# A change to a kernel

A Trainium2 kernel in raw Bass. Each change is traced through the code before it is run; then its result is given, and at the end why.

## The inputs

From the reference program:

~~~python
kernel_name = 'mk_xattn_ffn_d2_seqx_r4_5405a5'
~~~

The reference program's inputs, by name, type and shape:

~~~text
x: float32 [16, 100, 512]
ctx_512: float32 [16, 361, 128]
L0_xattn_Wq: float32 [2048, 512]
L0_xattn_w_kc_q: float32 [16, 128, 384]
L0_xattn_w_kc_kv: float32 [16, 128, 128]
L0_xattn_W_qr: float32 [16, 384, 64]
L0_xattn_W_kr: float32 [16, 128, 64]
L0_xattn_Wo: float32 [512, 2048]
L0_ffn_w_gate_up: float32 [4096, 512]
L0_ffn_w_proj: float32 [512, 2048]
L1_xattn_Wq: float32 [512, 512]
L1_xattn_Wkv_expand: float32 [1024, 128]
L1_xattn_Wout: float32 [512, 512]
L1_ffn_gate_weight: float32 [32, 512]
L1_ffn_gate_up_proj: float32 [32, 384, 512]
L1_ffn_down_proj: float32 [32, 512, 192]
L1_ffn_layer_alpha: float32 []
~~~

## The kernel

This version passes the check below. Parts that the changes do not touch are left out, as marked.

~~~python
from contextlib import ExitStack
import numpy as np
import concourse.bass as bass
from concourse import mybir
ALU = mybir.AluOpType
ACT = mybir.ActivationFunctionType
AX = mybir.AxisListType.X
F32 = mybir.dt.float32
F16 = mybir.dt.float16
BF16 = mybir.dt.bfloat16
P = 128
BATCH, SEQ, DIM = 16, 100, 512
# ... lines 13 to 17 left out
KEYS, DC = 361, 128
# ... lines 19 to 25 left out
NEXP, INTER, TOPK, TAU = 32, 192, 8, 0.05
# ... lines 27 to 31 left out
    def __init__(self, core, name, per=1, depth=0):
# ... lines 33 to 35 left out
    def after(self, n, part=None):
# ... lines 37 to 40 left out
    def __init__(self, core, name, slots, per, depth=0):
# ... lines 42 to 98 left out
    def __init__(self, core, ctx, tag, group, banks=2):
        self.core, self.group, self.tag = core, group, tag
# ... lines 101 to 192 left out
def prepare(core, w):
    nc = core.nc
    core.gate = (w["gateT"], w["alpha"])
# ... lines 196 to 210 left out
    with ExitStack() as ctx:
# ... lines 212 to 217 left out
        parts = core.sb(ctx, "kv_parts_sb", [P, 2, 4, 3, DC], F16)
# ... lines 219 to 236 left out
        with nc.Block() as block:
            @block.sync
            def _(sp):
# ... lines 240 to 243 left out
                def save_context(b, p):
                    sp.wait_ge(lo.sem, lo.after(b))
                    sp.dma_start(core.kv_parts[b], parts[:, p].rearrange("p q j d -> p (q j d)")
# ... lines 247 to 303 left out
            def _(pe):
# ... lines 305 to 330 left out
                for ring in (lat_turned, turned):
                    ring.start(pe)
# ... lines 333 to 342 left out
            def _(act):
                def context_hi(i, b, p):
                    act.wait_ge(saved[p].sem, saved[p].room(i))
                    act.wait_ge(roped.sem, roped.after(b))
                    nc.scalar.activation(parts[:, p, 0], r[:, p], ACT.Copy).then_inc(hi.sem, 1)
                    act.wait_ge(turned.sem, turned.after(b))
                    nc.scalar.activation(lat_parts[:, p, 0, :], lat_cols(p), ACT.Copy).then_inc(hi.sem, 1)
                    nc.scalar.activation(parts[:, p, 2], key_cols(p), ACT.Copy).then_inc(hi.sem, 1)
# ... lines 351 to 376 left out
            def _(dve):
                def context_lo(b, p):
                    dve.wait_ge(hi.sem, hi.after(b, 1))
                    nc.vector.tensor_tensor(parts[:, p, 1], r[:, p], parts[:, p, 0], ALU.subtract
# ... lines 381 to 384 left out
                    nc.vector.tensor_tensor(parts[:, p, 3], key_cols(p), parts[:, p, 2], ALU.subtract
# ... lines 386 to 430 left out
        self.nc, self.core, D = core.nc, core, self.D
# ... lines 432 to 482 left out
def attention0(core, w_ternary, ln_next):
# ... lines 484 to 503 left out
    with ExitStack() as ctx:
# ... lines 505 to 533 left out
        with nc.Block() as block:
# ... lines 535 to 560 left out
            def _(pe):
                def queries(c, hp):
# ... lines 563 to 572 left out
                    for j, (w, a, k) in enumerate(terms):
# ... lines 574 to 576 left out
                def against_keys(c, hp):
# ... lines 578 to 586 left out
                    for j, (w, part) in enumerate(terms):
# ... lines 588 to 592 left out
                def scores(c, s, e):
# ... lines 594 to 602 left out
                    for hh in range(2 * e, 2 * e + 2):
                        for j, (a, k) in enumerate(((0, 2), (1, 2), (0, 3))):
# ... lines 605 to 623 left out
                def values(c, s):
# ... lines 625 to 631 left out
                    for j, (u, k, a) in enumerate(terms):
# ... lines 633 to 640 left out
                def output(c, i, first=0, last=HALF):
# ... lines 642 to 648 left out
                    spread_at = {n * HALF // len(units): u for n, u in enumerate(units)}
# ... lines 650 to 728 left out
            def _(act):
# ... lines 730 to 770 left out
                for c in range(NCH):
# ... lines 772 to 808 left out
                    else:
                        for m, units in enumerate(((3, 4, 5), (6, 7, 8), (9, 10, 11), ())):
# ... lines 811 to 929 left out
        self.core, self.nc, D = core, core.nc, self.D
# ... lines 931 to 1020 left out
    core.split_gu = nc.dram_tensor("split_gu", [PAIRS, P, KT, 2 * 2 * 2 * INTER], F16, kind="Internal").ap()
    core.split_d = nc.dram_tensor("split_d", [PAIRS, P, 2, 3 * DIM], F16, kind="Internal").ap()
# ... lines 1023 to 1254 left out
class Banks:
    def __init__(self, core, ctx, name, n, order):
        self.ps = core.banks(ctx, name, n)
        self.free = [core.sem(f"{name}{k}_free") for k in range(n)]
        self.place = {use: divmod(k, n) for k, use in enumerate(order)}
# ... lines 1260 to 1310 left out
def attention1(core, ln_all):
# ... lines 1312 to 1314 left out
    core.mask = core.hT_lo[0:SEQ, 0, 0:BATCH * NEXP].rearrange("p (b e) -> p b e", e=NEXP)
# ... lines 1316 to 1331 left out
    core.xtab = nc.dram_tensor("xtab", [ROWS, XCOLS], F32, kind="Internal").ap()
    core.acc = [nc.dram_tensor(f"acc{k}", [ROWS, DIM], F32, kind="Internal").ap() for k in range(2)]
# ... lines 1334 to 1340 left out
    with ExitStack() as ctx:
# ... lines 1342 to 1385 left out
        with nc.Block() as block:
# ... lines 1387 to 1419 left out
            def _(pe):
# ... lines 1421 to 1424 left out
                def sum_up(out, terms):
                    for n, (w, a) in enumerate(terms):
# ... lines 1427 to 1445 left out
                def scores(b):
# ... lines 1447 to 1458 left out
                    for m in range(KT):
                        for i, (a, k) in enumerate(((0, 0), (1, 0), (0, 1))):
# ... lines 1461 to 1474 left out
                def values(b):
# ... lines 1476 to 1479 left out
                    for m in range(KT):
                        for i, (w, a) in enumerate(((0, 0), (0, 1), (1, 0))):
# ... lines 1482 to 1673 left out
            def _(dve):
# ... lines 1675 to 1677 left out
                for n, (out, a, b, scale) in enumerate(((wq, 0, KT, W1_Q), (wkv, 2 * KT, 2 * KT + 2, W1_KV),
# ... lines 1679 to 1879 left out
NB = 4
GU_COLS = KT * 2 * INTER
RING = 2 * GU_COLS + 5 * DIM
# ... lines 1883 to 1887 left out
NX, NACC, NO = 8, 2, 3
class ExpertWeights:
    def __init__(self, core, ctx):
        self.core, self.nc = core, core.nc
        self.ring = core.sb(ctx, "ring", [P, NB * RING], F16)
        self.w_in = Slots(core, "expert_in", NB, per=96)
    def load(self, sp, e):
        core, q, x, r = self.core, e // 2, e % 2, e % NB * RING
        d, h = r + 2 * GU_COLS, P // 2
        sem = self.w_in[e % NB].sem
        main, tail = core.split_d[q][:, :, x * DIM:(x + 1) * DIM], core.split_d[q][x * h:(x + 1) * h, :, 2 * DIM:3 * DIM]
        def pair(rows, col, n):
            return self.ring[rows, d + col * DIM:d + (col + n) * DIM]
        sp.dma_start(self.ring[:, r:d].rearrange("p (k n) -> p k n", k=KT),
                     core.split_gu[q].rearrange("p k (e n) -> p k e n", e=2)[:, :, x, :]).then_inc(sem, 16)
        sp.dma_start(pair(slice(0, P), 0, 2).rearrange("p (h n) -> p h n", h=2), main).then_inc(sem, 16)
        sp.dma_start(pair(slice(0, h), 2, 2).rearrange("p (h n) -> p h n", h=2), tail).then_inc(sem, 16)
        sp.dma_start(pair(slice(h, P), 2, 1), main[0:h, 0, :]).then_inc(sem, 16)
        sp.dma_start(pair(slice(0, h), 4, 1), main[h:P, 0, :]).then_inc(sem, 16)
        sp.dma_start(pair(slice(h, P), 4, 1), tail[:, 0, :]).then_inc(sem, 16)
def route(core, t, ew, ln):
# ... lines 1909 to 1915 left out
    consts = core.sem("route_consts")
    mask = core.mask
    core.slots = core.sb(core.whole, "slot_rows", [P, TABLE], mybir.dt.int32)
    core.sources = core.sb(core.whole, "slot_sources", [P, TABLE], mybir.dt.int32)
    core.xg = core.sb(core.whole, "xg", [P, NX, XCOLS], F32)
    core.tile_tab = core.sb(core.whole, "tile_tab", [1, TABLE // GROUP, 3, GROUP], mybir.dt.int32)
    core.end_tab = core.sb(core.whole, "end_tab", [1, NEXP], mybir.dt.int32)
    core.ident_h = core.sb(core.whole, "ident_h", [P, P], F16)
    with ExitStack() as ctx:
# ... lines 1925 to 1939 left out
        after = core.sb(ctx, "tile_after", [NEXP, TILES], BF16)
# ... lines 1941 to 1946 left out
        listf = core.sb(ctx, "slots_f", [P, 2, TILES], F32)
        rank_ps = core.banks(ctx, "rank_ps", 1)[0]
        cnt_ps = core.banks(ctx, "count_ps", 1)[0]
        list_ps = core.banks(ctx, "list_ps", 1)[0]
        rank = rank_ps[0:SEQ, :].rearrange("p (b e) -> p b e", e=NEXP)
        countT = cnt_ps[0:NEXP, 0:P]
        base_end = cnt_ps[:, P:P + 2 * NEXP]
        end_col = cnt_ps[0:NEXP, 3 * P:3 * P + 1]
        expert_row = cnt_ps[0:1, 2 * P - 64:2 * P - 64 + TILES]
        slot_list = list_ps[:, 0:TILES]
        assert 2 * NEXP <= P - 64 and 2 * P - 64 + TILES <= 3 * P
        def one_hot(out, n, of):
            return nc.vector.tensor_tensor(out, iota8[:, 0:n, :], of.unsqueeze(1).to_broadcast([SEQ, n, TOPK]),
                                           ALU.is_equal)
        with nc.Block() as block:
            @block.sync
            def _(sp):
                for e in range(NB):
                    ew.load(sp, e)
            @block.tensor
            def _(pe):
                pe.wait_ge(consts, 1)
                for b in range(BATCH):
                    last = nc.tensor.matmul(countT, mask[:, b, :], ones[0:SEQ, :], start=(b == 0), stop=(b == BATCH - 1))
                last.then_inc(counted, 1)
                nc.tensor.matmul(rank, core.unseen[:, 0, :], mask[:, :, :], start=True, stop=False,
                                 skip_group_check=True)
                for b in range(BATCH - 1):
                    later = BATCH - 1 - b
                    last = nc.tensor.matmul(rank[:, b + 1:BATCH, :], ones[0:SEQ, 0:SEQ],
                                            mask[:, b:b + 1, :].to_broadcast([SEQ, later, NEXP]),
                                            start=False, stop=(b == BATCH - 2), skip_group_check=True)
                last.then_inc(counted, 1)
                pe.wait_ge(chain, TILES_STEP)
                pe.wait_ge(consts, TRI_MADE)
                nc.tensor.matmul(base_end, cnt_b[:, :], tri[:, :, :].rearrange("p h e -> p (h e)"), start=True, stop=True)
                nc.tensor.matmul(end_col, tri[:, 1, :], cnt_b[:, 0:1], start=True, stop=True).then_inc(based, 1)
                pe.wait_ge(chain, AFTER_STEP)
                nc.tensor.matmul(expert_row, ones[0:NEXP, 0:1], after[:, :], start=True, stop=True).then_inc(placed, 1)
                for b in range(BATCH):
                    pe.wait_ge(rank_hot.sem, rank_hot.after(b))
                    pe.wait_ge(tile_id.sem, tile_id.after(b))
                    for k in range(TOPK):
                        n = b * TOPK + k
                        last = nc.tensor.matmul(slot_list, hot_j[:, b % OH, :, k], hot_id[:, b % OH, k, :],
                                                start=(n == 0), stop=(n == NU - 1))
                    last.then_inc(hot_used.sem, 1)
            @block.scalar
            def _(act):
                nc.scalar.activation(core.ident_h[:, :], core.ident[:, :], ACT.Copy)
                act.wait_ge(consts, ROUTE_CONSTS)
                for b in range(BATCH):
                    act.wait_ge(tile_hot.sem, tile_hot.after(b))
                    if b >= OH:
                        act.wait_ge(hot_used.sem, hot_used.after(b - OH))
                    nc.scalar.activation(hot_id[:, b % OH], hot_q[:, b % OH].rearrange("p n k -> p k n"), ACT.Copy,
                                         scale=token[:, b:b + 1]).then_inc(tile_id.sem, 1)
            @block.gpsimd
            def _(pool):
                n = [0]
                def const(ins):
                    n[0] += 1
                    ins.then_inc(consts, 1)
                const(nc.gpsimd.memset(ones[:, :], 1.0))
                const(nc.gpsimd.tensor_copy(tri[:, 0, :], core.unseen[0:NEXP, 0, 0:NEXP]))
                pool.wait_ge(consts, n[0])
                const(nc.gpsimd.tensor_tensor(tri[:, 1, :], tri[:, 0, :], core.ident_b[0:NEXP, 0:NEXP], ALU.add))
                assert n[0] == TRI_MADE
                const(nc.gpsimd.iota(spread[:, 0, :, :], [[1, 2], [1, NEXP]], base=0, channel_multiplier=0,
                                     allow_small_or_imprecise_dtypes=True))
                const(nc.gpsimd.iota(endT[:, 0:1], [[0, 1]], base=1, channel_multiplier=1,
                                     allow_small_or_imprecise_dtypes=True))
                const(nc.gpsimd.iota(tile_of[:, :], [[1, TILES]], base=0, channel_multiplier=0,
                                     allow_small_or_imprecise_dtypes=True))
                pool.wait_ge(consts, n[0])
                const(nc.gpsimd.tensor_copy(iota8[:, :, :], tile_of[0:SEQ, :].unsqueeze(2).to_broadcast([SEQ, TILES, TOPK])))
                const(nc.gpsimd.memset(tiles[:, :, :], 0.0))
                const(nc.gpsimd.iota(token[:, :], [[SEQ, BATCH]], base=1, channel_multiplier=1,
                                     allow_small_or_imprecise_dtypes=True))
                const(nc.gpsimd.iota(spare[:, :], [[0, 1]], base=TOK + 1, channel_multiplier=1,
                                     allow_small_or_imprecise_dtypes=True))
# ... lines 2028 to 2033 stand in the diff
                def done(ins):
                    n[0] += 1
                    ins.then_inc(chain, 1)
                    dve.wait_ge(chain, n[0])
                def tt(out, a, b, op):
                    done(nc.vector.tensor_tensor(out, a, b, op))
                def ts(out, a, x, y, op0, op1=None):
                    if op1 is None:
                        done(nc.vector.tensor_scalar(out, a, x, None, op0))
                    else:
                        done(nc.vector.tensor_scalar(out, a, x, y, op0, op1))
                dve.wait_ge(counted, 1)
                ts(cnt[:, 0, :], countT, (P - 1) / 2.0, 1.0 / P, ALU.add, ALU.mult)
                ts(cnt[:, 1, :], cnt[:, 0, :], ROUND, None, ALU.add)
                ts(cnt_b[:, :], cnt[:, 1, :], ROUND, 1.0, ALU.subtract, ALU.max)
                assert n[0] == TILES_STEP
                dve.wait_ge(based, 1)
                dve.wait_ge(consts, ROUTE_CONSTS)
                ts(room[:, :], base_end[:, 2 * NEXP - 1:2 * NEXP], -1.0 / NEXP, TILES / NEXP, ALU.mult, ALU.add)
                ts(endT[:, 1:2], endT[:, 0:1], room[0:NEXP, 0:1], ROUND, ALU.mult, ALU.add)
                done(nc.vector.scalar_tensor_tensor(endT[:, 2:3], endT[:, 1:2], ROUND, end_col, ALU.subtract, ALU.add))
                ts(spread[:, 1, :, :], spread[:, 0, :, :], room[:, 0:1], ROUND, ALU.mult, ALU.add)
                done(nc.vector.scalar_tensor_tensor(spread[:, 1, :, :], spread[:, 1, :, :], ROUND,
                                                    base_end.rearrange("p (h e) -> p h e", h=2), ALU.subtract, ALU.add))
                ts(shift[:, :], spread[0:SEQ, 1, 0, :], -float(P), FAR, ALU.mult, ALU.add)
                ts(core.end_tab[:, :], spread[0:1, 1, 1, :], 1.0, None, ALU.add)
                ts(after[:, :], tile_of[0:NEXP, :], endT[:, 2:3], None, ALU.is_ge)
                assert n[0] == AFTER_STEP
                dve.wait_ge(counted, 2)
                tt(sel[:, :, :], shift[:, :].unsqueeze(1).to_broadcast([SEQ, BATCH, NEXP]), rank, ALU.subtract)
                tt(sel[:, :, :], sel[:, :, :], mask[:, :, :], ALU.mult)
                for b in range(BATCH):
                    nc.vector.max(z8[:, b, :], sel[:, b, :]).then_inc(z_top, 1)
                dve.wait_ge(z_top, BATCH)
                ts(pos, z8, -1.0, FAR, ALU.mult, ALU.add)
                ts(q, pos, -(P - 1) / 2.0, 1.0 / P, ALU.add, ALU.mult)
                ts(q, q, ROUND, None, ALU.add)
                ts(q, q, ROUND, None, ALU.subtract)
                ts(q16[:, :, :], q, 0.0, None, ALU.add)
                done(nc.vector.scalar_tensor_tensor(j8, q, -float(P), pos, ALU.mult, ALU.add))
                ts(j16[:, :, :], j8, 0.0, None, ALU.add)
                assert n[0] == PLACE_STEP
                for b in range(BATCH):
                    if b >= OH:
                        dve.wait_ge(tile_id.sem, tile_id.after(b - OH))
                    one_hot(hot_q[:, b % OH], TILES, q16[:, b, :]).then_inc(tile_hot.sem, 1)
                    if b >= OH:
                        dve.wait_ge(hot_used.sem, hot_used.after(b - OH))
                    one_hot(hot_j[:, b % OH], P, j16[:, b, :]).then_inc(rank_hot.sem, 1)
                    if b == 1:
                        dve.wait_ge(placed, 1)
                        e, f, g = (tiles[:, k, 0:TILES] for k in range(3))
                        ts(e, expert_row, NEXP - 1.0, None, ALU.min)
                        ts(f, e, -(NB - 1) / 2.0, 1.0 / NB, ALU.add, ALU.mult)
                        ts(f, f, ROUND, None, ALU.add)
                        ts(f, f, ROUND, None, ALU.subtract)
                        done(nc.vector.scalar_tensor_tensor(g, f, -float(NB), e, ALU.mult, ALU.add))
                        def table(k):
                            return core.tile_tab[:, :, k, :]
                        def grouped(k):
                            return tiles[:, k, :].rearrange("p (a g) -> p a g", g=GROUP)
                        ts(table(0), grouped(2), float(RING), None, ALU.mult)
                        ts(table(1), grouped(0), 1.0, None, ALU.add)
                        ts(table(2), grouped(0), float(DIM), None, ALU.add)
                dve.wait_ge(hot_used.sem, hot_used.after(BATCH - 1))
                ts(listf[:, 1, :], slot_list, 0.0, 2.0 * ROWS, ALU.is_equal, ALU.mult)
                tt(listf[:, 1, :], listf[:, 1, :], slot_list, ALU.add)
                ts(core.sources[:, 0:TILES], listf[:, 1, :], -1.0, None, ALU.add)
                ts(listf[:, 0, :], slot_list, 0.0, spare[:, 0:1], ALU.is_equal, ALU.mult)
                tt(listf[:, 0, :], listf[:, 0, :], slot_list, ALU.add)
                ts(core.slots[:, 0:TILES], listf[:, 0, :], -1.0, None, ALU.add)
ROUTE_CONSTS = 10
TRI_MADE = 3
TILES_STEP = 3
AFTER_STEP = TILES_STEP + 8
PLACE_STEP = AFTER_STEP + 9
def experts(core, t, ew, out):
    nc = core.nc
    x_in = Slots(core, "slots_in", NX, per=16)
    x_turned, x_copied = Steps(core, "x2_turned"), Steps(core, "x2_copied")
# ... lines 2114 to 2122 left out
    with ExitStack() as ctx:
# ... lines 2124 to 2142 left out
        with nc.Block() as block:
            @block.sync
            def _(sp):
                down.start(sp)
                for e in range(NEXP):
                    sp.wait_ge(ew.w_in[e % NB].sem, ew.w_in[e % NB].after(e // NB))
                    sp.sem_inc(w_ready, 1)
                    if e >= 2 and e - 2 + NB < NEXP:
                        end = sp.value_load(core.end_tab[0:1, e - 2:e - 1], min_val=1, max_val=TILES + 1)
                        sp.wait_ge(down.sem, end)
                        ew.load(sp, e - 2 + NB)
# ... lines 2154 to 2157 left out
                    for a in range(NACC):
                        sp.dma_start(total[a][:, piece(k)], flat(core.acc[a][0:TOK, :])[:, piece(k)]
                                     ).then_inc(back[k].sem, 16)
                for k in range(PARTS):
                    sp.wait_ge(summed, k + 1)
                    sp.dma_start(flat(out.rearrange("b s d -> (b s) d"))[:, piece(k)], total[0][:, piece(k)]
                                 ).then_inc(stored, 16)
                sp.wait_ge(stored, 16 * PARTS)
            @block.gpsimd
            def _(pool):
                def gather(i):
                    if i >= NX:
                        pool.wait_ge(x_turned.sem, x_turned.after(i - NX))
                    nc.gpsimd.indirect_dma_start(
                        out=xg[:, i % NX, :], out_offset=None, in_=core.xtab[:, :],
                        in_offset=bass.IndirectOffsetOnAxis(ap=core.sources[:, i:i + 1], axis=0),
                        bounds_check=ROWS - 1, oob_is_err=False).then_inc(x_in[i % NX].sem, 16)
                def scatter(i):
                    pool.wait_ge(weighed.sem, weighed.after(i))
                    if i >= NACC:
                        o = i - NACC
                        pool.wait_ge(put[o % NO].sem, put[o % NO].after(o // NO))
                    nc.gpsimd.indirect_dma_start(
                        out=core.acc[i % NACC][:, :],
                        out_offset=bass.IndirectOffsetOnAxis(ap=core.slots[:, i:i + 1], axis=0),
                        in_=rows[:, i % NO, :], in_offset=None, bounds_check=ROWS - 1, oob_is_err=True,
                        compute_op=ALU.add).then_inc(put[i % NO].sem, 16)
                for i in range(NX):
                    gather(i)
                for i in range(TILES):
                    scatter(i)
                    if i + NX < TILES:
                        gather(i + NX)
            @block.tensor
            def _(pe):
                place = {}
                def turn_x(i):
                    pe.wait_ge(x_in[i % NX].sem, x_in[i % NX].after(i // NX))
                    if i >= 2:
                        pe.wait_ge(x_copied.sem, x_copied.after(i - 2))
                    parts = xg[:, i % NX, 0:DIM].bitcast(F16)
                    for k in range(2 * KT):
                        last = nc.tensor.transpose(half(x_ps[i % 2], 2 * KT)[:, k, :], parts[:, k * P:(k + 1) * P],
                                                   core.ident_h[:, :])
                    last.then_inc(x_turned.sem, 1)
                def ring(i, col, n, parts=P):
                    return ew.ring[0:parts, bass.ds(place[i][0] + col, n)]
                TERMS = [(k, w, a) for k in range(KT) for w, a in ((0, 0), (0, 1), (1, 0))]
                def load_place(i):
                    _, regs = nc.values_load_multi_w_load_instructions(
                        core.tile_tab[0:1, i // GROUP, 0:2, :].rearrange("p k g -> p (k g)"),
                        engines=[mybir.EngineType.PE], min_val=0, max_val=(NB - 1) * RING,
                        skip_runtime_bounds_check_because="made from an expert's number modulo the ring's slots")
                    for g in range(GROUP):
                        place[i + g] = [regs[g], regs[GROUP + g]]
                def check_place(i):
                    place[i][1] = nc.s_assert_within(place[i][1], 1, NEXP)
                def up(i, terms):
                    if terms[0] == TERMS[0]:
                        pe.wait_ge(x_copied.sem, x_copied.after(i))
                        if i >= 2:
                            pe.wait_ge(made.sem, made.after(i - 2))
                        pe.wait_ge(w_ready, place[i][1])
                    for k, w, a in terms:
                        last = nc.tensor.matmul(g_ps[i % 2][:, 0:2 * INTER], xT[:, i % 2, a * KT + k, :],
                                                ring(i, (2 * k + w) * 2 * INTER, 2 * INTER),
                                                start=((k, w, a) == TERMS[0]), stop=((k, w, a) == TERMS[-1]))
                    if terms[-1] == TERMS[-1]:
                        last.then_inc(gu.sem, 1)
                def turn_h(i):
                    pe.wait_ge(h_lo.sem, h_lo.after(i))
                    if i >= 2:
                        pe.wait_ge(h_copied.sem, h_copied.after(i - 2))
                    out_ = half(h_ps[i % 2], 3)
                    both = hc[:, i % 2].rearrange("p h n -> p (h n)")
                    for pair in range(3):
                        last = nc.tensor.transpose(out_[:, pair, :], both[:, pair * P:(pair + 1) * P], core.ident_h[:, :])
                    last.then_inc(h_turned.sem, 1)
                def downs(i):
                    pe.wait_ge(h_copied.sem, h_copied.after(i))
# ... lines 2238 to 2244 stand in the diff
                load_place(0)
                check_place(0)
                turn_x(0)
                for i in range(TILES + 2):
                    if i >= 2:
                        downs(i - 2)
                    if i + 1 < TILES:
                        turn_x(i + 1)
                    if i < TILES:
                        up(i, TERMS[0:6])
                    if 1 <= i < TILES + 1:
                        turn_h(i - 1)
                    if i < TILES:
                        up(i, TERMS[6:9])
                    if i + 1 < TILES:
                        if (i + 1) % GROUP == 0:
                            load_place(i + 1)
                        check_place(i + 1)
                    if i < TILES:
                        up(i, TERMS[9:12])
            @block.scalar
            def _(act):
                col = {}
                def silu(i):
                    act.wait_ge(gu.sem, gu.after(i))
                    if i >= 2:
                        act.wait_ge(made.sem, made.after(i - 2))
                    nc.scalar.activation(sg[:, i % 2, :], g_ps[i % 2][:, 0:INTER], ACT.Silu, scale=1.0 / W2
                                         ).then_inc(gated.sem, 1)
                def high(i):
                    act.wait_ge(made.sem, made.after(i))
                    if i >= 2:
                        act.wait_ge(h_turned.sem, h_turned.after(i - 2))
                    nc.scalar.activation(hc[:, i % 2, 0, :], hf[:, i % 2, :], ACT.Copy).then_inc(h_hi.sem, 1)
                def copy_h(i):
                    act.wait_ge(h_turned.sem, h_turned.after(i))
                    if i >= 2:
                        act.wait_ge(down.sem, down.after(i - 2))
                    nc.scalar.activation(hT[:, i % 2], half(h_ps[i % 2], 3), ACT.Copy).then_inc(h_copied.sem, 1)
                def weigh(i):
                    if i % GROUP == 0:
                        _, regs = nc.values_load_multi_w_load_instructions(
                            core.tile_tab[0:1, i // GROUP, 2, :], engines=[mybir.EngineType.Activation],
                            min_val=0, max_val=DIM + NEXP - 1,
                            skip_runtime_bounds_check_because="made from an expert's number, at most NEXP - 1")
                        for g in range(GROUP):
                            col[i + g] = regs[g]
                    act.wait_ge(down.sem, down.after(i))
                    if i >= NO:
                        act.wait_ge(put[i % NO].sem, put[i % NO].after(i // NO - 1))
                    scale = xg[:, i % NX, bass.ds(col[i], 1)]
                    nc.scalar.activation(rows[:, i % NO, :], d_ps[i % 2][:, :], ACT.Copy, scale=scale
                                         ).then_inc(weighed.sem, 1)
                for i in range(TILES + 2):
                    if i >= 2:
                        weigh(i - 2)
                    if 1 <= i < TILES + 1:
                        copy_h(i - 1)
                    if i < TILES:
                        silu(i)
                        high(i)
            @block.vector
            def _(dve):
                def copy_x(i):
                    dve.wait_ge(x_turned.sem, x_turned.after(i))
                    if i >= 2:
                        dve.wait_ge(gu.sem, gu.after(i - 2))
                    nc.vector.tensor_copy(xT[:, i % 2], half(x_ps[i % 2], 2 * KT)).then_inc(x_copied.sem, 1)
                def product(i):
                    dve.wait_ge(gated.sem, gated.after(i))
                    if i >= 2:
                        dve.wait_ge(h_lo.sem, h_lo.after(i - 2))
                    nc.vector.scalar_tensor_tensor(hf[:, i % 2, :], sg[:, i % 2, :], 1.0 / W2,
                                                   g_ps[i % 2][:, INTER:2 * INTER], ALU.mult, ALU.mult
                                                   ).then_inc(made.sem, 1)
                def low(i):
                    dve.wait_ge(h_hi.sem, h_hi.after(i))
                    nc.vector.tensor_tensor(hc[:, i % 2, 1, :], hf[:, i % 2, :], hc[:, i % 2, 0, :], ALU.subtract
                                            ).then_inc(h_lo.sem, 1)
                copy_x(0)
# ... lines 2325 to 2341 left out
def build(nc, t, out):
    with ExitStack() as whole:
        core = Core(nc, whole)
        core.kv_parts = nc.dram_tensor("kv_parts", [BATCH, P, 4 * 3 * DC], F16, kind="Internal").ap()
        core.lat_parts = nc.dram_tensor("lat_parts", [P, 2, TOK], F16, kind="Internal").ap()
        core.ternary = nc.dram_tensor("ternary", [P, UNITS, DIM], BF16, kind="Internal").ap()
        core.combine = nc.dram_tensor("combine", [NEXP, TOK], F32, kind="Internal").ap()
        core.x_rows = core.sb(whole, "x_rows", [SEQ, BATCH, DIM], F32)
        core.hT_hi = core.sb(whole, "hT_hi", [P, KT, TOK], F16)
        core.hT_lo = core.sb(whole, "hT_lo", [P, KT, TOK], F16)
        core.ident = core.sb(whole, "ident", [P, P], F32)
        core.ident_b = core.sb(whole, "ident_b", [P, P], BF16)
        core.gsum = core.sb(whole, "gsum", [P, P], BF16)
        core.unseen = core.sb(whole, "unseen", [SEQ, 4, SEQ], BF16)
        core.causal = core.sb(whole, "causal", [SEQ, 4, SEQ], BF16)
        core.ones = core.sb(whole, "ones", [P, 1], F32)
        core.made = core.sem("const_made")
        core.descend = core.sb(whole, "descend", [SEQ, NEXP], F32)
# ... lines 2360 to 2379 left out
        core.accT = core.sb(whole, "accT", [P, KT, TOK], F32)
        ew = ExpertWeights(core, whole)
        route(core, t, ew, ln3)
        experts(core, t, ew, out)
# ... lines 2384 to 2421 left out
~~~

## The check

Each version is built for the chip and then run in the instruction-level simulator with its race detector on. The run must end, and the outputs must be finite and agree with the reference within bounds. A version can fail by a data race, a semaphore race, a deadlock, NaN or inf, wrong values, a read of memory that it has not written, or a refusal by the build. The simulator fills memory that was never written with NaN and refuses most reads of bytes that still belong to an earlier tile. The race detector takes semaphore waits and drains, with what follows from them, as order. Queue order serves between TensorE's matmuls and transposes, except in the row-tile case below; on another engine it does not order a compute instruction's write after an earlier compute instruction's read, whatever the distance. It also counts as data races, when nothing orders them, two engines on one PSUM bank and 32-partition quadrant, reads included; two matmuls from different row tiles of one tiling mode into one bank and quadrant; and two Pool instructions in which different Q7 cores both read or both write the same 16 partitions, the cores being counted from each operand's start partition. A wait on an engine's compute instruction covers its earlier compute instructions. Most reads of SBUF or PSUM bytes last written under another tensor's name are refused, padding included.

## Change 1, to the kernel above

~~~diff
--- before.py
+++ after.py
@@ -2028,6 +2028,9 @@
                 assert n[0] == ROUTE_CONSTS
                 nc.gpsimd.memset(core.xg[:, :, :], 0.0).then_inc(consts, 1)
                 pool.wait_ge(consts, ROUTE_CONSTS + 1)
+                below = ew.ring[P // 2:P, :].rearrange("p (n c) -> p n c", n=NB)
+                nc.gpsimd.memset(below[:, :, 2 * GU_COLS + 3 * DIM:2 * GU_COLS + 4 * DIM], 0.0).then_inc(consts, 1)
+                pool.wait_ge(consts, ROUTE_CONSTS + 2)
             @block.vector
             def _(dve):
                 n = [0]
@@ -2238,7 +2241,7 @@
                     if i >= 2:
                         pe.wait_ge(weighed.sem, weighed.after(i - 2))
                     D = 2 * GU_COLS
-                    for n, (pair, col, parts) in enumerate(((0, 0, P), (0, 1, P), (1, 2, P), (1, 3, P // 2), (2, 4, P))):
+                    for n, (pair, col, parts) in enumerate(((0, 0, P), (0, 1, P), (1, 2, P), (1, 3, P), (2, 4, P))):
                         last = nc.tensor.matmul(d_ps[i % 2][:, :], hT[0:parts, i % 2, pair, :],
                                                 ring(i, D + col * DIM, DIM, parts), start=(n == 0), stop=(n == 4))
                     last.then_inc(down.sem, 1)
~~~

### Trace

1. The diff, hunk by hunk.
- Hunk 1, Pool block of `route`: adds a memset of `ew.ring`, partitions 64 to 127, columns `2*GU_COLS + 3*DIM` to `2*GU_COLS + 4*DIM` of each of the NB = 4 slots. It increments `consts`, and a new wait for `ROUTE_CONSTS + 2` follows.
- Hunk 2, `downs` in `experts`: term n = 3 (pair 1, col 3) goes from 64 to 128 partitions, for `hT[0:parts, i % 2, 1, :]` and for `ring(i, D + 3*DIM, DIM, parts)`. The output stays `d_ps[i % 2]`.

2. Shapes. With DIM = 512, KT is taken as 4, which fits `TERMS[9:12]` ending a list of 3·KT terms. GU_COLS = 4·2·192 = 1536 and RING = 3072 + 2560 = 5632. The view `p (n c) -> p n c` gives [64, 4, 5632]. The memset covers c = 4608..5119: ring columns 4608..5119 in slot 0, 10240..10751 in slot 1, 21504..22015 in slot 3, below the width 22528. No allocation is added.

3. Does a DMA of `ew.load` overlap the memset? The sync block runs `ew.load(sp, e)` for e = 0..3 with no wait, so any overlap is unordered. For e = 0, d = 3072:
- gate/up: all rows, 0..3071;
- `pair(slice(0, P), 0, 2)`: all rows, 3072..4095;
- `pair(slice(0, h), 2, 2)`: rows 0..63, 4096..5119;
- `pair(slice(h, P), 2, 1)`: rows 64..127, 4096..4607;
- both `pair(..., 4, 1)`: 5120..5631.

Rows 64..127 at 4608..5119 are written by none of them. Other slots shift by 5632·(e % NB), and the reloads for e = 4..31 repeat the pattern. The region is disjoint from every load, and the zeros last through all experts.

4. Legality and neighbours on Pool. The operand is SBUF, F16, start partition 64, 64 partitions, byte offset 9216. The check counts cores from the operand's start partition, so core 0 writes partitions 64..79 here, while in the `core.xg` memset core 4 writes those partitions. Is that the counted Pool race? `pool.wait_ge(consts, ROUTE_CONSTS + 1)` stands between the two. Only Pool's instructions increment `consts` in the printed code, so 11 needs all ten constants and the `xg` memset complete. The new wait for 12 orders the memset before Pool's later gathers and scatters.

5. Do the waits on `consts` become ambiguous? PE waits for 1 and 3, ACT and DVE wait for 10. The twelfth increment is issued only after Pool has observed 11, so it cannot fill any lower count. Pool's wait for 12 is met by the memset's own increment, so nothing can stall there.

6. Is the memset ordered before PE reads those bytes? For tile 0: the memset completes, Pool passes the wait for 12, and later issues `gather(0)`, which adds 16 to `x_in[0].sem`. `turn_x(0)` opens with `pe.wait_ge(x_in[i % NX].sem, x_in[i % NX].after(i // NX))`, and `downs(0)` comes at loop trip i = 2, after that wait. Every later `downs`, up to `downs(TILES - 1)`, follows it too. The bytes are written under the name `ring`, the name the matmul reads. Earlier users of these bytes lie in earlier blocks; the allocation context is printed (`ExpertWeights(core, whole)`), the block boundary's code is left out.

7. Are the new `hT` rows written and finite? `copy_h` writes all of `hT[:, i % 2]` from `half(h_ps[i % 2], 3)`. `turn_h` transposes three 128-column pieces of `both`, 2·192 = 384 columns: pair 1 holds hi 128..191 in rows 0..63 and lo 0..63 in rows 64..127. Term n = 2 already reads pair 1 over 128 rows, behind `pe.wait_ge(h_copied.sem, h_copied.after(i))`, and `copy_h(i + 2)` waits for `down.after(i)`. The same two waits cover term 3. A non-finite lo value would already poison term 2.

8. Values. Term 3 becomes hi[128:192]·tail (rows 0..63, unchanged) plus lo[0:64]·0. The fp32 sum gains exact zeros. `start=(n == 0)` and `stop=(n == 4)` are unchanged, and the output is still 128 × 512 fp32, one bank, the limit in the Trainium skill's page "PSUM — Partial Sum Buffer". All five matmuls now use 128 rows, so no row-tile pair exists in this group. The register offset `place[i][0]` is at most 3·5632 = 16896, and 16896 + 4608 + 512 = 22016 stays in bounds.

9. Weighing. No race, stall, unwritten read or numeric change was found. The riskiest new access is the memset running beside the unwaited weight DMAs. It is closed by `pair(slice(h, P), 2, 1)`, which stops at 4607, and `pair(slice(h, P), 4, 1)`, which starts at 5120. The PE read of the zeros is closed by `pool.wait_ge(consts, ROUTE_CONSTS + 2)` through the gather's semaphore. The version should pass.

Verdict before the run: it passes the check (chance of passing: 88 in 100).

### Result

The version passed the check. It also gave the right result on a Trainium2 chip.

## Why change 1 passed

A near version failed with a data race:

~~~text
RaceCondition: Serialization hazard (Pool instruction with Q7 core 4 writing SBUF partitions 64-79 then Pool instruction with Q7 core 0 writing SBUF partitions 64-79): the earlier instruction is Pool instruction #219 and engine Pool is only synchronized with Pool instructions through #214 when the current instruction issues; two Q7 cores both reading, or both writing, the same 16 SBUF partitions at the same time can corrupt data and hang the Pool engine (seen on trn2 hardware). Make the Pool engine wait for the earlier instruction's completion before it issues the current one.
Earlier instruction:
[cut]
~~~

From that version to this one:

~~~diff
--- before.py
+++ after.py
@@ -2028,4 +2028,5 @@
                 assert n[0] == ROUTE_CONSTS
                 nc.gpsimd.memset(core.xg[:, :, :], 0.0).then_inc(consts, 1)
+                pool.wait_ge(consts, ROUTE_CONSTS + 1)
                 below = ew.ring[P // 2:P, :].rearrange("p (n c) -> p n c", n=NB)
                 nc.gpsimd.memset(below[:, :, 2 * GU_COLS + 3 * DIM:2 * GU_COLS + 4 * DIM], 0.0).then_inc(consts, 1)
~~~

The new read is term `(1, 3, P)` in `downs`. It pairs rows 64..127 of `hT` pair 1 with rows 64..127 of `ring` at columns 4608..5119 of each slot. No DMA of `ew.load` writes that region: `pair(slice(h, P), 2, 1)` ends at 4607 and `pair(slice(h, P), 4, 1)` starts at 5120. The memset zeroes it, so the added products are zero.

The weak place is on Pool. The `core.xg` memset starts at partition 0, so core 4 writes partitions 64..79. The `below` memset starts at partition 64, and the check counts cores from an operand's start partition, so there core 0 writes them. The deciding rule is stated in the near version's message: two Q7 cores must not both write, or both read, the same 16 partitions at once, so Pool must wait for the earlier instruction's completion. `pool.wait_ge(consts, ROUTE_CONSTS + 1)` is that wait, for 11.

The near version lacks this line. Its message reports core 4 then core 0 writing partitions 64-79, likely these two memsets, although their bytes differ.

The Trainium skill's page "GPSIMD Engine Reference" says that consecutive Pool instructions are no barrier between cores. The near version on a chip: not run.

The trace in hindsight. Step 4 decided it: it named core 4 against core 0 on partitions 64..79 and closed the pair with `pool.wait_ge(consts, ROUTE_CONSTS + 1)`, the line whose absence fails the near version. Step 9 ranked the memset beside the weight DMAs as riskiest and left that wait out. Step 2 took KT = 4 by inference from `TERMS[9:12]`, since its definition is left out. Step 6 rested on left-out code for earlier users of the `ring` bytes, and step 7 on the unprinted shapes of `hc` and `hT`. The pass shows that none of these three hid a fault that the check finds, and the chip run confirms the values.

To carry over. When a Pool instruction is added whose operand starts at another partition than that of the Pool instruction before it, and both write or both read the same 16 partitions, check that Pool waits for the earlier one's completion in between, even where the tensors differ.
